# A change to a kernel

A Trainium2 kernel in raw Bass. Each change is traced through the code before it is run; then its result is given, and at the end why.

## The inputs

From the reference program:

~~~python
kernel_name = 'mk_adaln_ffn_d2_seqx_r4_fa6ca3'
~~~

The reference program's inputs, by name, type and shape:

~~~text
x: float32 [4, 512, 512]
cond_2048: float32 [4, 512]
L0_cond_W_ih: float32 [512, 1536]
L0_cond_W_hh: float32 [512, 1536]
L0_cond_b_ih: float32 [1536]
L0_cond_b_hh: float32 [1536]
L0_ffn_weight: float32 [512, 512]
L0_ffn_lora_A: float32 [8, 16, 512]
L0_ffn_lora_B: float32 [8, 512, 16]
L0_ffn_router_w: float32 [8, 512]
L1_ffn_gate_w: float32 [8, 512]
L1_ffn_gate_b: float32 [8]
L1_ffn_w1: float32 [8, 1024, 512]
L1_ffn_b1: float32 [8, 1024]
L1_ffn_w2: float32 [8, 512, 512]
L1_ffn_b2: float32 [8, 512]
~~~

## The kernel

This version passes the check below. Parts that the changes do not touch are left out, as marked.

~~~python
import numpy as np
import concourse.bass as bass
from concourse import mybir
from contextlib import ExitStack
F32 = mybir.dt.float32
F16 = mybir.dt.float16
I32 = mybir.dt.int32
U32 = mybir.dt.uint32
AX = mybir.AxisListType.X
ACT = mybir.ActivationFunctionType
ALU = mybir.AluOpType
B, T, D = 4, 512, 512
P = 128
K = D // P
TB = 64
NB = T // TB
N = B * TB
G3 = 3 * K
E = 8
RANK = 16
HALF = (K * 2 * D + K * D) // 2
UPW = K * 2 * D
WIDTH = 1024
PER = 5
CUTS = tuple(HALF * i // PER for i in range(PER + 1))
# ... lines 26 to 31 stand in the diff
FB = T // FT
FN = B * FT
NT = (2 * FN + E * (P - 1)) // P
SLOT = 6
HEAD = 29
TAIL = 9
EVEN, ODD = (NT + 1) // 2, NT // 2
assert NT == 15 and HEAD + NT * SLOT + TAIL == FT
PICKED, LAST_RING = 2, 4
HELD = 2
HELD_TURN = (8, 10)
HELD_AT = (NT - HELD) * P
def ring(f):
    return LAST_RING if f == FB - 1 else 2
def loads(f, j):
    if f < FB - 1:
        return f * (ODD if j % 2 else EVEN) + j // 2 + 1
# ... lines 49 to 118 left out
def adaln_ffn_kernel(nc, x, h0, grid, w_ih, w_hh, b_ih, b_hh, w_base, lora_a, lora_b, w_router,
                     w_gate, b_gate, w_moe, b1, b2, ident, sel_all, iota_e, iota_f, out):
    scratch = nc.dram_tensor("moe_split", (2 * E, P, 2, HALF), F16).ap()
    gates_in = nc.dram_tensor("gates_in", (NB, P, GIB), F32).ap()
    up_rows = nc.dram_tensor("up_rows", (2, 2 * K * E, P), F16).ap()
    x_rows = nc.dram_tensor("x_rows", (NT * P, 2 * D), F16).ap()
    y_rows = nc.dram_tensor("y_rows", (NT * P, D), F32).ap()
    ctx = ExitStack()
    with ctx:
        def sb(name, shape, dt):
            return ctx.enter_context(nc.sbuf_tensor(name, shape, dt))
# ... lines 130 to 133 left out
        whh = sb("whh", [P, 2, K, 3 * D], F16)
        wih = sb("wih", [P, 2, K, 3 * D], F16)
        wm = sb("wm", [P, 2, 2, 2, HALF], F16)
        wbase = sb("wbase", [P, 2, K, D], F16)
        wlr = sb("wlr", [P, 2, K, RW], F16)
        wlb = sb("wlb", [P, 2, D], F16)
        wgs = sb("wgs", [P, 2, K, E], F16)
        gm = sb("gm", [P, 2, B, K, D], F16)
        gi = sb("gi", [P, 2, G3, B, TB], F32)
        hxs = sb("hxs", [P, 2, 2, K, B, FT], F16)
        xr = sb("xr", [P, K, B, FT], F32)
        x1 = sb("x1", [P, K, B, FT], F32)
        x1s = sb("x1s", [P, 2, K, B, FT], F16)
        brow = sb("brow", [P, 2, 2 * D], F16)
        b2w = sb("b2w", [RANKS, D], F16)
        mix = sb("mix", [P, B, RANKS], F16)
        mixt = sb("mixt", [RANKS, B, P], F16)
        bg = sb("bg", [P, E], F32)
        idt = sb("idt", [P, P], F32)
        id16 = sb("id16", [P, P], F16)
        tri = sb("tri", [P, P], F16)
        ones = sb("ones", [P, P], F16)
        ones_as = sb("ones_as", [P, P], F16)
        iote = sb("iote", [P, E], F32)
        iott = sb("iott", [P, 2 * E], F32)
        iotf = sb("iotf", [P, 2 * K], F32)
# ... lines 160 to 172 stand in the diff
        seq_h = sb("seq_h", [P, K * B, 2], F32)
        lg = sb("lg", [P, B, E], F32)
        top = sb("top", [P, B, E], F32)
        tix = sb("tix", [P, B, E], U32)
        tif = sb("tif", [P, B, 2], F32)
        tdf = sb("tdf", [P, B, 2], F32)
        tpr = sb("tpr", [P, 2, B, 2], F32)
        pick = sb("pick", [P, B, 2, E], F32)
        tw = sb("tw", [P, B, 2, E], F32)
        dense = sb("dense", [P, B, E], F32)
        both = sb("both", [P, B, E], F16)
        over = sb("over", [P, E, K], F32)
        full = sb("full", [P, K], F32)
        tiles = sb("tiles", [P, E], F32)
        last = sb("last", [P, E], F32)
        first = sb("first", [P, E], F32)
# ... lines 189 to 199 left out
        gws = sb("gws", [P, 2, B, K, E], F16)
        neg16 = sb("neg16", [P, P], F16)
        none = sb("none", [P, P], F16)
# ... lines 203 to 208 left out
        ring_w = [wm[:, 0], wm[:, 1],
                  whh[:, :, :, :].rearrange("p w k n -> p (w k n)").rearrange("p (a b n) -> p a b n", a=2, b=2),
                  gi[:, :, :, :, :].rearrange("p a m b t -> p (a m b t)").bitcast(F16).rearrange(
# ... lines 212 to 227 left out
        h_in = na[:, :, :].rearrange("p a o -> p (a o)")[:, 0:K * B]
# ... lines 229 to 237 left out
        gmt = [v.bitcast(F16).rearrange("p (a k n) -> p a k n", a=2, k=K) for v in
# ... lines 239 to 255 left out
        x2s = [unit(7 + b).rearrange("p (a n) -> p a n", a=2) for b in range(B)]
        axw = sig.rearrange("p (b e r) -> p b e r", b=B, e=E)
        axs = unit(4).rearrange("p (a n) -> p a n", a=2)
        got = [[xr_f[:, b * D:(b + 1) * D], x1s_f32[:, b * D:(b + 1) * D]] for b in range(B)]
        bank_g = [pb(f"bank_g{i}") for i in range(2)]
        bank = [pb(f"bank{i}") for i in range(4)]
        bank_l = [pb(f"bank_l{i}") for i in range(2)]
        turned = [bank_g[0], bank_g[1], bank_l[1], bank[3]]
        back = [bank, bank, [bank_l[0], bank_l[1], bank_l[0], bank_l[1]]]
        added = [bank[0], bank[1], bank_g[0], bank_g[1]]
        held_ps = [bk[:, :].bitcast(F16).rearrange("p (a b n) -> p a b n", a=2, b=B) for bk in bank_g]
        half_l = [bk[:, :].bitcast(F16).rearrange("p (a k n) -> p a k n", a=2, k=K) for bk in bank_l]
        bank_glu, bank_lin, bank_down = bank[0:3]
        bank_xt = bank[3][:, :].bitcast(F16).rearrange("p (a k n) -> p a k n", a=2, k=K)
        bank_yt = half_l[0]
        p_low = [bk[:, 0:2 * RW].rearrange("p (b c) -> p b c", c=RW) for bk in bank_l]
        p_log, p_rank = (bank_l[1][:, i * B * E:(i + 1) * B * E].rearrange("p (b e) -> p b e", e=E) for i in range(2))
# ... lines 273 to 289 stand in the diff
            const_in bias_in gate_bias_in h0_in bias_row_in b2_in mix_zero l0_in x_in grid_in block_in row_stored zeroed rows_zero
            setup_dve zero_set const_set warm wih_hi whh_hi b2_hi b1_mm b1_hi l0_hi wih_split whh_split b1_split b2_split l0_split moe_lo moe_hi
            bias_zero bi_sum bi_ready bias_hi bias_row h_hi h_new h_ready gates_mm now_in rz_pre n_pre rz_done n_done gru_chain h_kept
            x_hi x_split gi_mm gi_done grid_chain grid_a grid_r grid_hi
            gmt_mm gmt_out gw_mm gw_hi gw_split
            low_mm top_diff top_prob route_chain axw_done axt_mm mix_done mix_mm mix_out ax_hi ax_lo l0_mm x1_done x1_hi x1_lo
            sample_mm x2_hi x2_sub x2_lo gate_mm pick_done rank_mm slots_done eid_done hot_done scattered
            xt_mm xt_out up_mm sig_done lin_done y_done y_hi y_lo yt_mm yt_out down_mm d_out
            scaled combined back_mm final_done out_stored
            held_prob held_split held_mm held_out held_hi held_lo half_done none_set pick_half
        """.split()
        S = {n: sem(n) for n in names}
        stage_in = [sem("stage_in_a"), sem("stage_in_b")]
        stored = [sem("stored_a"), sem("stored_b")]
        gi_stored = [sem("gi_stored_a"), sem("gi_stored_b")]
        gi_in = [sem("gi_in_a"), sem("gi_in_b")]
        up_in = [sem(f"up_in_{i}") for i in range(LAST_RING)]
        down_in = [sem(f"down_in_{i}") for i in range(LAST_RING)]
        rows_in = [sem("rows_in_a"), sem("rows_in_b")]
        y_stored = [sem("y_stored_a"), sem("y_stored_b")]
        gathered = [sem(f"gathered_{b}") for b in range(B)]
        wih_in = [sem(f"wih_in_{part}") for part in ("r_a", "r_b", "z", "n")]
        whh_in = [sem(f"whh_in_{gate}") for gate in "rzn"]
        block = ctx.enter_context(nc.Block())
        GRU_CHAIN = 3
        def part_of(w, q):
            return w.rearrange("p (k n) -> p k n", k=K)[:, :, q * D:(q + 1) * D]
        def wih_part(v, c):
            q, k = ((0, slice(0, K // 2)), (0, slice(K // 2, K)), (1, slice(0, K)), (2, slice(0, K)))[c]
# ... lines 319 to 324 stand in the diff
            return slice(at % HALF, at % HALF + D)
        def weights(f, j):
            return ring_w[j % ring(f)]
        def uses(f, h, par):
            return f * (ODD if par else EVEN) + h
        @block.sync
        def _(sp):
            sp.dma_start(xv, x[0]).then_inc(S["x_in"], 16)
            for c in range(2):
                sp.dma_start(wih_part(wm32[0], c), wih_part(w_ih, c)).then_inc(wih_in[c], 16)
            for dst, src in ((bi[:, :], b_ih), (bh[:, :], b_hh)):
                sp.dma_start(dst, src).then_inc(S["gate_bias_in"], 16)
            for c in range(2, 4):
                sp.dma_start(wih_part(wm32[0], c), wih_part(w_ih, c)).then_inc(wih_in[c], 16)
            sp.dma_start(h_in, h0.rearrange("p k b -> p (k b)")).then_inc(S["h0_in"], 16)
            sp.wait_ge(S["bias_zero"], 1)
# ... lines 341 to 537 left out
            for j in range(NT):
                if 4 <= j + 2 < NT:
                    load_rows(f, j + 2)
                if j + LAST_RING < NT:
                    for n in range(K):
                        load_up(f, j + LAST_RING, n)
                if j and j + LAST_RING - 1 < NT and j + LAST_RING - 1 >= LAST_RING:
                    for n in range(2):
                        load_down(f, j + LAST_RING - 1, n)
                if 0 < j <= NT - HELD:
                    store_y(f, j - 1)
            store_last(f)
            sp.wait_ge(S["out_stored"], 16 * 2 * (FB - 1 + B))
        @block.tensor
        def _(pe):
            mm = nc.tensor.matmul
# ... lines 554 to 567 stand in the diff
                    pe.wait_ge(S["whh_split"], 3)
                for j in range(K):
                    mm(out_strip(1, j, P), bias_to[:, :], strip(bias_n[:, :], j), start=True, stop=False)
# ... lines 571 to 577 stand in the diff
                k, w, a = GI[j]
                if j == 0 and v * G3 + m >= len(bank):
                    pe.wait_ge(S["gi_done"], v * G3 + (m + 1 - len(bank)))
                b = slice(v * TB // 2, (v + 1) * TB // 2) if v < 2 else slice(0, TB)
                n = b.stop - b.start
                i = mm(bank[m % len(bank)][:, 0:B * n].rearrange("p (b t) -> p b t", b=B), wih[:, w, k, m * P:(m + 1) * P],
                       xs[x_of(v) % 2][:, a, k].rearrange("p (b t) -> p b t", b=B)[:, :, b],
                       start=(j == 0), stop=(j == len(GI) - 1))
                if j == len(GI) - 1:
                    i.then_inc(S["gi_mm"], 1)
            def low(f, half):
                for c in range(2):
                    for j, (k, w, a) in enumerate(LOW):
                        i = mm(p_low[half][:, c], hxs[:, f % 2, a, k, half * 2 + c], wlr[:, w, k],
                               start=(j == 0), stop=(j == len(LOW) - 1))
                i.then_inc(S["low_mm"], 1)
            def base(f, lo, hi):
                for o, k, w, a in BASE[lo:hi]:
                    mm(bank[o][:, :], wbase[:, w, k, o * P:(o + 1) * P],
# ... lines 597 to 600 left out
            def clear(v):
                mm(v, none[:, :], wlb[:, 0], start=True, stop=False, skip_group_check=True)
            def early_base(f, lo, hi):
# ... lines 604 to 607 left out
                for o, k, w, a in EARLY_BASE[lo:hi]:
# ... lines 609 to 612 left out
                    mm(columns(bank[o][:, :], slice(0, EARLY)), wbase[:, w, k, o * P:(o + 1) * P],
                       hxs[:, f % 2, a, k, :, 0:EARLY], start=False, stop=False, skip_group_check=True)
            def late_base(f):
                for o, k, w, a in BASE:
                    mm(columns(bank[o][:, :], slice(EARLY, FT)), wbase[:, w, k, o * P:(o + 1) * P],
                       hxs[:, f % 2, a, k, :, EARLY:], start=False, stop=False, skip_group_check=True)
            def lora(f, o):
                for w, a in PARTS:
                    i = mm(bank[o][:, :], wlb[:, w, o * P:(o + 1) * P], axs[:, a],
                           start=False, stop=(a == 1), skip_group_check=True)
                i.then_inc(S["l0_mm"], 1)
            def sample(f, lo, hi):
                for b, k, w, a in SAMPLE[lo:hi]:
                    if (b, w, a) == (0, 0, 0):
                        pe.wait_ge(S["x1_lo"], f * K + k + 1)
                    i = mm(bank[b][:, :], x1s[:, a, k, b], gm[:, w, b, k],
# ... lines 629 to 631 left out
            def sub_hi(f, b):
                pe.wait_ge(S["x2_hi"], f * B + b + 1)
                mm(bank[b][:, :], neg16[:, :], x2s[b][:, 0], start=False, stop=True, skip_group_check=True
                   ).then_inc(S["x2_sub"], 1)
            def gate(f, b):
                if b == 0:
                    pe.wait_ge(S["x1_lo"], (f + 1) * K)
                for j, (k, w, a) in enumerate(LOW):
                    i = mm(p_log[:, b], x1s[:, a, k, b], gws[:, w, b, k], start=(j == 0), stop=(j == len(LOW) - 1))
                i.then_inc(S["gate_mm"], 1)
            def rank(f):
                pe.wait_ge(S["pick_done"], f + 1)
                for b in range(B):
                    for c in range(b + 1):
                        mm(p_rank[:, b], (tri if c == b else ones)[:, :], both[:, c], start=(c == 0), stop=(c == b))
                for c in range(B):
                    i = mm(p_count, ones[:, :], both[:, c], start=(c == 0), stop=(c == B - 1))
# ... lines 649 to 731 left out
            def add_held(f, i, b):
                if i == 0:
                    if b > 1:
                        pe.wait_ge(S["half_done"], b - 1)
                    mm(added[b][:, :], held_zero, held_t[0][:, 0].rearrange("p b n -> p (b n)"), start=True, stop=False,
                       skip_group_check=True)
                pe.wait_ge(S["held_lo"], i + 1)
                for k in range(K):
                    for w, a in PARTS:
                        r = mm(added[b][:, k * P:(k + 1) * P], held_y[i][:, a, k], held_t[i][:, w, b], start=False,
# ... lines 742 to 744 left out
            def turn_back(f, b, banks):
                pe.wait_ge(S["mix_out"], f + 1)
                pe.wait_ge(S["combined"], f * B + b + 1)
                for k in range(K):
                    nc.tensor.transpose(banks[b][:, k * P:(k + 1) * P], got[b][0][:, k * P:(k + 1) * P], idt[:, :])
                    r = mm(banks[b][:, k * P:(k + 1) * P], b2w[:, k * P:(k + 1) * P], mixt[:, b],
# ... lines 751 to 768 left out
            def pick_rows(f, j):
                pe.wait_ge(S["hot_done"], j + 1)
                for a in range(2):
# ... lines 772 to 774 left out
                    for k in range(K):
                        for b in range(B):
                            i = mm(bank_g[a][:, k * P:(k + 1) * P], x2s[b][:, a, k * P:(k + 1) * P], hot[:, j, b],
                                   start=(b == 0), stop=(b == B - 1))
                i.then_inc(S["xt_mm"], 1)
            def keep_busy(f, s):
                if s == min(IDLE):
                    pe.wait_ge(S["slots_done"], f + 1)
                for _ in range(IDLE.get(s, 0)):
                    mm(bank_l[1][:, :], id16[:, :], gm[:, 0, 0, 0], start=True, stop=True, skip_group_check=True)
# ... lines 785 to 793 left out
            def up(f, h, par, u):
# ... lines 795 to 799 left out
                for n in range(*UP_CUT[u]):
# ... lines 801 to 803 left out
                    if k is None:
                        mm(bk[:, :], ones_as[:, :], ring_b[j % ring(f)][:, half * D:(half + 1) * D],
                           start=False, stop=True).then_inc(S["up_mm"], 1)
                    else:
                        at = k * 2 * D + half * D
                        mm(bk[:, :], xgt[:, a, k], weights(f, j)[:, at // HALF, w, up_at(at)], start=(c == 0), stop=False)
# ... lines 810 to 815 left out
            def down(f, h, par, u):
# ... lines 817 to 824 left out
                for n in range(*DOWN_CUT[u]):
                    k, w, a = DOWN[n]
                    i = mm(bank_down[:, :], yt[:, a, k], weights(f, j)[:, 1, w, up_at(UPW + k * D)],
# ... lines 828 to 897 left out
            def gate_grid(b, k):
                pe.wait_ge(S["gmt_out"], (b + 1) * K)
                pe.wait_ge(S["l0_split"], 4)
                for n, (j, w, a) in enumerate(LOW):
                    i = mm(p_gw[:, b, k], gmt[j][:, a, k], wgs[:, w, j], start=(n == 0), stop=(n == len(LOW) - 1))
# ... lines 903 to 913 left out
            pe.wait_ge(S["bias_zero"], 4)
# ... lines 915 to 925 left out
                if s in GW_AT:
                    gate_grid(*GW_AT[s])
                if s == B1_AT:
                    nc.tensor.transpose(bank_l[1][0:2 * K * E, 0:P], b1s.rearrange("p e g k -> p (e g k)"), idt[:, :]
                                        ).then_inc(S["b1_mm"], 1)
            pe.wait_ge(S["l0_split"], 4)
            pe.wait_ge(S["gw_split"], 1)
            pe.wait_ge(S["const_set"], 1)
            pe.wait_ge(S["b2_in"], 16 * 3)
            for g in range(1, FB):
                blk(g, True)
            blk(FB, False)
        @block.scalar
        def _(act):
            def run(dst, src, func, **kw):
                return nc.scalar.activation(dst, src, func, **kw)
# ... lines 942 to 954 stand in the diff
            def gru(t, col):
                gru_rz(t)
                gru_n(t)
                if col is not None:
                    gates_now(t + 1, col)
            def gi_out(v, m):
                act.wait_ge(S["gi_mm"], v * G3 + (m + 1))
                if m % (G3 // 2) == 0 and v in (3, 4, 5, 7, 8):
                    act.wait_ge(gi_stored[m // (G3 // 2)], 16 * (v - 2 if v < 6 else v - 3))
                b = slice(v * TB // 2, (v + 1) * TB // 2) if v < 2 else slice(0, TB)
                n = b.stop - b.start
                run(gi[:, 1 if 1 < v < 6 else 0, m, :, b],
                    bank[m % len(bank)][:, 0:B * n].rearrange("p (b t) -> p b t", b=B), ACT.Identity, bias=bi[:, m:m + 1]).then_inc(S["gi_done"], 1)
            def x_hi(v):
                act.wait_ge(S["x_in"], x_of(v) * 16 + 16)
                if v > 2:
                    act.wait_ge(S["gi_mm"], v * G3 - G3)
                run(xs[x_of(v) % 2][:, 0], xv, ACT.Copy, scale=AS).then_inc(S["x_hi"], 1)
            def moe_hi(c):
# ... lines 974 to 979 left out
                run(wm[:, 1, q % 2, 0, lo:hi], wm32[0][:, q % 2 * HALF + lo:q % 2 * HALF + hi],
                    ACT.Copy, scale=WS).then_inc(S["moe_hi"], 1)
            def grid_abs(b, k):
                act.wait_ge(S["grid_chain"], b * GRID_CHAIN + 2)
                run(g_a, g_t, ACT.Abs, scale=-1.0, bias=iotf[:, k:k + 1]).then_inc(S["grid_a"], 1)
            def grid_hat(b, k):
# ... lines 986 to 990 left out
                run(g_r, g_a, ACT.Relu, scale=-WS, bias=ws_col[:, 0:1]).then_inc(S["grid_r"], 1)
                act.wait_ge(S["grid_r"], i + 1)
                run(gm[:, 0, b, k], g_r, ACT.Copy).then_inc(S["grid_hi"], 1)
            def grid_out(b, j):
# ... lines 995 to 997 left out
                run(gmt[j], half_l[0], ACT.Copy).then_inc(S["gmt_out"], 1)
            def l0_hi(q):
                act.wait_ge(S["l0_in"], (16, 32, 64, 96)[q])
                if q < 2:
                    run(wbase[:, 0, 2 * q:2 * q + 2].rearrange("p k n -> p (k n)"), stage_l0, ACT.Copy, scale=WS
                        ).then_inc(S["l0_hi"], 1)
                if q == 2:
                    run(wlr[:, 0, :, 0:P], stage_l0[:, 0:D].rearrange("p (k n) -> p k n", k=K), ACT.Copy, scale=WS)
                    run(wlb[:, 0], stage_l0[:, D:2 * D], ACT.Copy, scale=WS).then_inc(S["l0_hi"], 1)
                if q == 3:
                    run(wlr[:, 0, :, P:], stage_l0[:, 0:K * E].rearrange("p (k n) -> p k n", k=K), ACT.Copy, scale=WS)
                    run(wgs[:, 0], stage_l0[:, K * E:2 * K * E].rearrange("p (k n) -> p k n", k=K), ACT.Copy, scale=WS
                        ).then_inc(S["l0_hi"], 1)
            def prelude(s):
                v, at, n = visit(s)
                if s == 0:
                    act.wait_ge(S["const_in"], 16 * 3)
                    run(id16[:, :], idt[:, :], ACT.Copy)
                    run(neg16[:, :], idt[:, :], ACT.Copy, scale=-WS)
                if s == B2_AT:
                    act.wait_ge(S["bias_in"], 16 * 3)
                    run(b2_rows[:, 0], b2f, ACT.Copy).then_inc(S["b2_hi"], 1)
# ... lines 1020 to 1032 left out
                if s == GW_HI:
                    act.wait_ge(S["gw_mm"], B * K)
                    run(gws[:, 0], p_gw, ACT.Copy, scale=1 / WS).then_inc(S["gw_hi"], 1)
                if s + 1 in L0_AT:
                    l0_hi(L0_AT.index(s + 1))
                if s == B1_AT + 1:
                    act.wait_ge(S["b1_mm"], 1)
                    run(b1_rows[:, 0], bank_l[1][0:2 * K * E, 0:P], ACT.Copy, scale=WS).then_inc(S["b1_hi"], 1)
            def head(s, f):
                if s in (3, 17):
                    which = int(s == 17)
                    act.wait_ge(S["top_diff"], f * 2 + which + 1)
                    run(tpr[:, which], tdf[:, :, :], ACT.Sigmoid, scale=1 / PS).then_inc(S["top_prob"], 1)
                if s == 5 and f == FB - 1:
                    for half in range(2):
                        act.wait_ge(S["axt_mm"], f + half + 1)
                        cols = slice(half * 2 * P, (half + 1) * 2 * P)
                        run(axs[:, 0, cols], bank_l[half][:, 0:2 * P], ACT.Copy, scale=LORA_SCALE / WS).then_inc(S["ax_hi"], 1)
                if s == 5 and f < FB - 1:
                    act.wait_ge(S["axt_mm"], f + 1)
                    run(axs[:, 0], bank_l[0][:, :], ACT.Copy, scale=LORA_SCALE / WS).then_inc(S["ax_hi"], 1)
                if 8 <= s < 8 + K:
                    act.wait_ge(S["x1_done"], f * K + s - 7)
                    run(x1s[:, 0, s - 8], x1[:, s - 8], ACT.Copy, scale=AS).then_inc(S["x1_hi"], 1)
# ... lines 1057 to 1072 left out
            def mix_out(f):
                act.wait_ge(S["mix_mm"], f + 1)
                run(mixt[:, :, :], half_l[0][0:RANKS, 0], ACT.Copy).then_inc(S["mix_out"], 1)
            def y_held(f, i):
                act.wait_ge(S["down_mm"], f * NT + NT - HELD + i + 1)
                run(held_y[i][:, 0].rearrange("p b n -> p (b n)"), bank_down[:, :], ACT.Copy, scale=AS / PS
                    ).then_inc(S["held_hi"], 1)
            def held_out(i):
                act.wait_ge(S["held_mm"], i + 1)
                run(held_t[i], held_ps[i], ACT.Copy).then_inc(S["held_out"], 1)
            def last_end(f):
                def scaled(b):
                    act.wait_ge(gathered[b], (f + 1) * 32)
                    run(got[b][0], got[b][0], ACT.Copy, scale=kept_p[:, b, 0:1]).then_inc(S["scaled"], 1)
# ... lines 1087 to 1091 left out
            def x2_hi(f, b):
                act.wait_ge(S["sample_mm"], f * B + b + 1)
                run(x2s[b][:, 0], bank[b][:, :], ACT.Copy, scale=1 / WS).then_inc(S["x2_hi"], 1)
            def x2_lo(f, b):
                act.wait_ge(S["x2_sub"], f * B + b + 1)
                run(x2s[b][:, 1], bank[b][:, :], ACT.Copy, scale=1 / WS).then_inc(S["x2_lo"], 1)
            def rows_out(f, h, par):
                if f == FB - 1 and 2 * h + par < PICKED:
                    act.wait_ge(S["pick_half"], 2 * h + par + 1)
                    run(xgt[:, 0].rearrange("p k n -> p (k n)"), bank_g[0][:, :], ACT.Copy)
                    act.wait_ge(S["xt_mm"], f * NT + (2 * h + par) + 1)
                    run(xgt[:, 1].rearrange("p k n -> p (k n)"), bank_g[1][:, :], ACT.Copy).then_inc(S["xt_out"], 1)
                else:
                    act.wait_ge(S["xt_mm"], f * NT + (2 * h + par) + 1)
                    run(xgt, bank_xt, ACT.Copy).then_inc(S["xt_out"], 1)
            def down_out(f, h, par):
                act.wait_ge(S["down_mm"], f * NT + (2 * h + par) + 1)
                act.wait_ge(y_stored[par], 16 * (uses(f, h, par) + 1))
                run(yo[par], bank_down[:, :], ACT.Copy, scale=1 / PS).then_inc(S["d_out"], 1)
            def slot(f, h, par, u, first=False, more=True):
                j = 2 * h + par
                if u == 1:
                    act.wait_ge(S["up_mm"], 2 * (f * NT + j) + 1)
                    run(sig, bank_glu[:, :], ACT.Sigmoid, scale=1.702 / PS).then_inc(S["sig_done"], 1)
# ... lines 1116 to 1120 left out
                if u == 4:
                    act.wait_ge(S["y_done"], f * NT + j + 1)
                    run(ys[:, 0], yf, ACT.Copy).then_inc(S["y_hi"], 1)
                if u == 5:
# ... lines 1125 to 1129 left out
                    run(yt, bank_yt, ACT.Copy).then_inc(S["yt_out"], 1)
                    if f == FB - 1 and j in HELD_TURN:
                        held_out(HELD_TURN.index(j))
            def end(f, i):
                if i == 1:
                    down_out(f, NT // 2, 0)
                if 4 <= i < 4 + B:
                    b = i - 4
                    act.wait_ge(gathered[b], (f + 1) * 32)
                    run(got[b][0], got[b][0], ACT.Copy, scale=tpr[:, 1, b, 0:1]).then_inc(S["scaled"], 1)
# ... lines 1140 to 1171 left out
            run(warm, warm, ACT.Sigmoid)
            def wih_hi(c):
                act.wait_ge(wih_in[c], 16)
                run(wih_part(wih[:, 0].rearrange("p k n -> p (k n)"), c), wih_part(wm32[0], c), ACT.Copy,
                    scale=WS).then_inc(S["wih_hi"], 1)
            def whh_hi(q):
                act.wait_ge(whh_in[q], 16)
                run(part_of(whh[:, 0].rearrange("p k n -> p (k n)"), q), part_of(wm32[1], q), ACT.Copy,
                    scale=WS).then_inc(S["whh_hi"], 1)
# ... lines 1181 to 1194 left out
            act.wait_ge(S["bias_zero"], 2)
            run(bias_n[0:2 * 32], bias_f, ACT.Copy, scale=WS).then_inc(S["bias_hi"], 1)
# ... lines 1197 to 1207 left out
                gru(s, None if ends else s + 1)
                prelude(s)
                if ends:
                    act.wait_ge(S["gi_done"], 6 * G3 if s + 1 == TB else NV * G3)
                    gates_now(s + 1, (s + 1) % FT)
            for g in range(1, FB):
                blk(g, True)
            blk(FB, False)
        @block.vector
        def _(dve):
            V = nc.vector
            tt_, ts_, stt_ = V.tensor_tensor, V.tensor_scalar, V.scalar_tensor_tensor
            def gru(t):
                n = [0]
                def link(i):
                    n[0] += 1
# ... lines 1224 to 1232 stand in the diff
                V.tensor_tensor_scan(pairs["na"], pairs["r"], pairs["seq_n"], 0.0, ALU.mult, ALU.add
                                     ).then_inc(S["n_pre"], 1)
                tt_(seq_h[:, :, 1:2], z_new, hh[:, :, 1:2], ALU.mult)
                link(ts_(omz[:, :, 1:2], z_new, -AS, AS, ALU.mult, ALU.add))
                dve.wait_ge(S["n_done"], t + 1)
                V.tensor_tensor_scan(early_scan, pairs["omz"], pairs["seq_h"], 0.0, ALU.mult, ALU.add
                                     ).then_inc(S["h_hi"], 1)
                V.tensor_tensor_scan(pairs["hh"], pairs["omz"], pairs["seq_h"], 0.0, ALU.mult, ALU.add
                                     ).then_inc(S["h_new"], 1)
                dve.wait_ge(S["h_hi"], t + 2)
                dve.wait_ge(S["h_kept"], t + 1)
                V.tensor_copy(hs_hi, early_hi)
                dve.wait_ge(S["h_new"], t + 1)
                tt_(hs_lo, hh[:, :, 1], early_hi, ALU.subtract).then_inc(S["h_ready"], 1)
            def x_lo(v, q):
                dve.wait_ge(S["x_hi"], x_of(v) + 1)
                k = slice(2 * q, 2 * q + 2)
                i = stt_(xs[x_of(v) % 2][:, 1, k], xv[:, k], AS, xs[x_of(v) % 2][:, 0, k], ALU.mult, ALU.subtract)
# ... lines 1251 to 1276 left out
            def grid_op(b, j):
# ... lines 1278 to 1281 left out
                if j == 0:
                    i = ts_(g_t, g_in, 1.0, 0.5 * (D - 1), ALU.add, ALU.mult)
# ... lines 1284 to 1289 left out
            def prelude(s):
# ... lines 1291 to 1297 left out
                if s == 0:
                    dve.wait_ge(S["bias_in"], 16 * 3)
                    step(ts_(b1s[:, :, 1], b1s[:, :, 1], 1.0, None, ALU.add))
                    step(ts_(bg[:, :], bg[:, :], PS, None, ALU.mult))
# ... lines 1302 to 1304 left out
                if s == TRI_AT:
                    dve.wait_ge(S["const_set"], 1)
                    step(V.tensor_tensor_scan(tri[:, :], ones[:, :], idt[:, :], 0.0, ALU.mult, ALU.add))
# ... lines 1308 to 1321 left out
            def link(i):
                linked[0] += 1
                i.then_inc(S["route_chain"], 1)
                dve.wait_ge(S["route_chain"], linked[0])
            def route_a(which, f):
                if which:
                    dve.wait_ge(S["gate_mm"], f * B + B)
                    link(tt_(lg[:, :, :], p_log, bg[:, :].unsqueeze(1).to_broadcast([P, B, E]), ALU.add))
                else:
                    dve.wait_ge(S["low_mm"], f * 2 + 2)
                    V.tensor_copy(lg[:, 0:2], p_low[0][:, :, P:])
                    link(V.tensor_copy(lg[:, 2:4], p_low[1][:, :, P:]))
                for b in range(B):
                    i = V.max(top[:, b], lg[:, b])
                link(i)
            def route_b():
                for b in range(B):
                    i = V.max_index(tix[:, b], top[:, b], lg[:, b])
                tt_(tdf[:, :, 0:1], top[:, :, 0:1], top[:, :, 1:2], ALU.subtract)
                tt_(tdf[:, :, 1:2], top[:, :, 1:2], top[:, :, 0:1], ALU.subtract).then_inc(S["top_diff"], 1)
                link(i)
                link(V.tensor_copy(tif[:, :, :], tix[:, :, 0:2]))
            def route_c():
                link(tt_(pick[:, :, :, :], iote[:, :].unsqueeze(1).unsqueeze(1).to_broadcast([P, B, 2, E]),
                         tif[:, :, :].unsqueeze(3).to_broadcast([P, B, 2, E]), ALU.is_equal))
            def x1_sum(f, o):
# ... lines 1348 to 1352 left out
                stt_(x1[:, o].rearrange("p b t -> p (b t)"), bank[o][:, :], 1 / PS,
                     xr[:, o].rearrange("p b t -> p (b t)"), ALU.mult, ALU.add).then_inc(S["x1_done"], 1)
            def x1_low(f, o):
                dve.wait_ge(S["x1_hi"], f * K + o + 1)
                stt_(x1s[:, 1, o].rearrange("p b t -> p (b t)"), x1[:, o].rearrange("p b t -> p (b t)"), AS,
                     x1s[:, 0, o].rearrange("p b t -> p (b t)"), ALU.mult, ALU.subtract).then_inc(S["x1_lo"], 1)
            def head(s, f):
# ... lines 1360 to 1363 left out
                if s == 3:
                    route_c()
                    dve.wait_ge(S["top_prob"], f * 2 + 1)
                    link(tt_(tw[:, :, :, :], pick[:, :, :, :], tpr[:, 0].unsqueeze(3).to_broadcast([P, B, 2, E]), ALU.mult))
                    link(tt_(dense[:, :, :], tw[:, :, 0], tw[:, :, 1], ALU.add))
                if s == 4:
                    for q in range(2):
                        tt_(axw[:, 2 * q:2 * q + 2], p_low[q][:, :, 0:P].rearrange("p b (e r) -> p b e r", e=E),
                            dense[:, 2 * q:2 * q + 2].unsqueeze(3).to_broadcast([P, 2, E, RANK]), ALU.mult
# ... lines 1373 to 1388 left out
                if s == 14 and f == FB - 1:
                    link(V.tensor_tensor_scan(count, ones[:, :], ones[:, :], 0.0, ALU.mult, ALU.add))
                if s == 17:
                    route_c()
                    tt_(both[:, :, :], pick[:, :, 0], pick[:, :, 1], ALU.add).then_inc(S["pick_done"], 1)
                if s == 18:
                    dve.wait_ge(S["rank_mm"], f + 1)
                    link(tt_(over[:, :, :], p_count.unsqueeze(2).to_broadcast([P, E, K]),
                             full[:, :].unsqueeze(1).to_broadcast([P, E, K]), ALU.is_gt))
                    tt_(place[:, :, :], p_rank, own_at[:, :].unsqueeze(1).to_broadcast([P, B, E]), ALU.add)
                    link(V.tensor_reduce(tiles[:, :], over[:, :, :], AX, ALU.add))
                    link(V.tensor_tensor_scan(last[:, :], ones[:, 0:E], tiles[:, :], 0.0, ALU.mult, ALU.add))
                    link(tt_(first[:, :], last[:, :], tiles[:, :], ALU.subtract))
                if s == 19:
                    link(stt_(beyond[:, :], first[:, :], float(P), over_at[:, :], ALU.mult, ALU.add))
                    link(stt_(past[:, :, :], p_rank, float(P), beyond[:, :].unsqueeze(1).to_broadcast([P, B, E]),
                              ALU.is_ge, ALU.mult))
                    link(tt_(place[:, :, :], place[:, :, :], past[:, :, :], ALU.add))
                    link(tt_(tw[:, :, :, :], pick[:, :, :, :], place[:, :, :].unsqueeze(2).to_broadcast([P, B, 2, E]),
                             ALU.mult))
                    link(V.tensor_reduce(slot_f[:, :, :], tw[:, :, :, :], AX, ALU.add))
                    V.tensor_copy(slot_u[:, :, :], slot_f[:, :, :]).then_inc(S["slots_done"], 1)
                if s == 20 and f == FB - 1:
                    for j in range(PICKED):
                        link(ts_(in_tile[:, j], slot_f[:, :, :], 1.0 - P * j, None, ALU.add))
                        link(tt_(equal, count.unsqueeze(1).unsqueeze(1).to_broadcast([P, B, 2, P]),
                                 in_tile[:, j].unsqueeze(3).to_broadcast([P, B, 2, P]), ALU.is_equal))
                        tt_(hot[:, j], equal[:, :, 0], equal[:, :, 1], ALU.add).then_inc(S["hot_done"], 1)
                        dve.wait_ge(S["hot_done"], j + 1)
                if s == 21:
                    link(tt_(upto[:, :, :], last[:, :].unsqueeze(1).to_broadcast([P, 2 * E, E]),
                             iott[:, :].unsqueeze(2).to_broadcast([P, 2 * E, E]), ALU.is_le))
                    link(V.tensor_reduce(eid_f[:, :], upto[:, :, :], AX, ALU.add))
                    ts_(eid[:, :], eid_f[:, :], float(E - 1), None, ALU.min).then_inc(S["eid_done"], 1)
                if s == 22:
                    dve.wait_ge(S["top_prob"], f * 2 + 2)
                    link(tt_(tw[:, :, :, :], pick[:, :, :, :], tpr[:, 1].unsqueeze(3).to_broadcast([P, B, 2, E]), ALU.mult))
                    link(tt_(dense[:, :, :], tw[:, :, 0], tw[:, :, 1], ALU.add))
                if s == 23:
# ... lines 1428 to 1430 left out
                    link(V.tensor_copy(parts[:, :, 0:2], dense[:, :, :].unsqueeze(2).to_broadcast([P, B, 2, E])))
                    tt_(parts[:, :, 2], dense[:, :, :], parts[:, :, 0], ALU.subtract).then_inc(S["mix_done"], 1)
            def slot(f, h, par, u):
# ... lines 1434 to 1438 left out
                if u == 3:
                    dve.wait_ge(S["lin_done"], f * NT + j + 1)
                    stt_(yf, bank_glu[:, :], AS / (PS * PS), sig, ALU.mult, ALU.mult).then_inc(S["y_done"], 1)
# ... lines 1442 to 1446 left out
            def last_slot(f, j):
                if j == 0:
                    V.memset(held_zero, 0.0)
                    for i in range(HELD):
                        ts_(beyond_at[:, i], slot_f[:, :, :], float(HELD_AT + i * P), None, ALU.is_ge)
                    link(ts_(slot_c, slot_f[:, :, :], float(HELD_AT - 1), None, ALU.min))
                if j == 1:
                    link(tt_(held_p, beyond_at, tpr[:, 1].unsqueeze(1).to_broadcast([P, HELD, B, 2]), ALU.mult))
                    tt_(kept_p, tpr[:, 1], held_p[:, 0], ALU.subtract).then_inc(S["held_prob"], 1)
                    dve.wait_ge(S["held_prob"], 1)
                    link(tt_(held_p[:, 0], held_p[:, 0], held_p[:, 1], ALU.subtract))
                if j == 2:
                    link(tt_(held_q, held_p[:, :, :, 0], held_p[:, :, :, 1], ALU.add))
                    link(V.tensor_copy(held_h[:, 0], held_q))
                    link(tt_(held_h[:, 1], held_q, held_h[:, 0], ALU.subtract))
                if j in (3, 5):
                    i = j // 2 - 1
                    link(ts_(in_tile[:, i], slot_f[:, :, :], 1.0 - (HELD_AT + i * P), None, ALU.add))
                    link(tt_(equal, count.unsqueeze(1).unsqueeze(1).to_broadcast([P, B, 2, P]),
                             in_tile[:, i].unsqueeze(3).to_broadcast([P, B, 2, P]), ALU.is_equal))
                if j in (4, 6):
                    i = j // 2 - 2
                    link(tt_(held_hot, equal[:, :, 0], equal[:, :, 1], ALU.add))
                    for a in range(2):
                        r = tt_(held_s[i][:, a], held_hot, held_h[:, a, i].unsqueeze(2).to_broadcast([P, B, P]), ALU.mult)
# ... lines 1472 to 1475 left out
            def y_held(i):
                dve.wait_ge(S["held_hi"], i + 1)
                stt_(held_y[i][:, 1].rearrange("p b n -> p (b n)"), bank_down[:, :], AS / PS,
                     held_y[i][:, 0].rearrange("p b n -> p (b n)"), ALU.mult, ALU.subtract).then_inc(S["held_lo"], 1)
            def last_end(f):
                def combine(b):
                    dve.wait_ge(S["scaled"], f * B + b + 1)
                    stt_(got[b][0], got[b][1], kept_p[:, b, 1:2], got[b][0], ALU.mult, ALU.add
                         ).then_inc(S["combined"], 1)
                def add_back(b):
                    dve.wait_ge(S["back_mm"], f * B + b + 1)
                    tt_(x1[:, :, b], turned[b][:, :].rearrange("p (k t) -> p k t", k=K), x1[:, :, b], ALU.add
                        ).then_inc(S["half_done"], 1)
                def add_held(b):
                    dve.wait_ge(S["held_mm"], HELD + b + 1)
                    dve.wait_ge(S["half_done"], b + 1)
                    stt_(x1[:, :, b], added[b][:, :].rearrange("p (k t) -> p k t", k=K), 1 / AS, x1[:, :, b],
                         ALU.mult, ALU.add).then_inc(S["final_done"], 1)
# ... lines 1494 to 1506 left out
            def end(f, i):
                if i >= 5:
                    b = i - 5
                    dve.wait_ge(S["back_mm"], f * B + b + 1)
                    tt_(x1[:, :, b], back[f][b][:, :].rearrange("p (k t) -> p k t", k=K), x1[:, :, b], ALU.add
                        ).then_inc(S["final_done"], 1)
                if 4 <= i < 4 + B:
                    b = i - 4
                    dve.wait_ge(S["scaled"], f * B + b + 1)
                    stt_(got[b][0], got[b][1], tpr[:, 1, b, 1:2], got[b][0], ALU.mult, ALU.add
# ... lines 1517 to 1553 left out
            def whh_lo(q):
                dve.wait_ge(S["whh_hi"], q + 1)
                stt_(part_of(whh[:, 1].rearrange("p k n -> p (k n)"), q), part_of(wm32[1], q), WS,
                     part_of(whh[:, 0].rearrange("p k n -> p (k n)"), q), ALU.mult, ALU.subtract
                     ).then_inc(S["whh_split"], 1)
            for clean in (rz, omz):
                step(V.memset(clean[:, :, :], 0.0))
            step(V.memset(hh[:, :, :], 0.0))
            for clean in (hs, hs_early):
                step(V.memset(clean[:, :, :], 0.0))
            step(V.memset(rz[:, 0:K * B, 1:GROUP - 1], 1.0))
            step(V.memset(ws_col[:, :], WS))
# ... lines 1566 to 1570 left out
            step(ts_(hh[:, :, 1:2], h_in.unsqueeze(2), AS, None, ALU.mult))
            step(V.tensor_copy(early_hi, hh[:, :, 1]))
            V.tensor_copy(hs_hi, early_hi).then_inc(S["h_hi"], 1)
            tt_(hs_lo, hh[:, :, 1], early_hi, ALU.subtract).then_inc(S["h_ready"], 1)
# ... lines 1575 to 1587 left out
        def _(pool):
            Q = nc.gpsimd
            def keep(t, par, col):
                pool.wait_ge(S["h_ready"], t + 2)
                Q.tensor_copy(hxs[:, par, :, :, :, col].rearrange("p s k b -> p s (k b)"), hs_new
                              ).then_inc(S["h_kept"], 1)
            def scatter(f, b):
# ... lines 1595 to 1598 left out
                for c in range(2):
                    Q.indirect_dma_start(x_rows, bass.IndirectOffsetOnAxis(ap=slot_u[:, b, c:c + 1], axis=0),
                                         unit(7 + b), None).then_inc(S["scattered"], 16)
            def gather(f, b):
# ... lines 1603 to 1609 left out
                for c in range(2):
                    Q.indirect_dma_start(got[b][c], None, y_rows,
                                         bass.IndirectOffsetOnAxis(ap=at[:, b, c:c + 1], axis=0)
                                         ).then_inc(gathered[b], 16)
            def blk(g, gru_on):
# ... lines 1615 to 1623 left out
                            keep(s + g * FT, g % 2, s)
                end = HEAD + NT * SLOT
                steps(0, 20)
                if f == FB - 2:
                    pool.wait_ge(S["l0_mm"], (f + 1) * K)
                    Q.memset(spare_rows[:, 0:4 * D], 0.0).then_inc(S["rows_zero"], 1)
                for b in range(B):
                    steps(20 + b, 21 + b)
                    scatter(f, b)
                steps(20 + B, end + 2)
                for b in range(B):
                    steps(end + 2 + b, end + 3 + b)
                    gather(f, b)
                steps(end + 2 + B, FT)
            Q.memset(warm, 0.0).then_inc(S["warm"], 1)
            Q.memset(bias_f, 0.0).then_inc(S["bias_zero"], 1)
# ... lines 1640 to 1646 stand in the diff
            Q.tensor_scalar(bi[:, :], bi[:, :], PS, None, ALU.mult).then_inc(S["bi_ready"], 1)
            for n in ("h_kept", "d_out"):
                Q.sem_inc(S[n], 1)
            for s in y_stored:
                Q.sem_inc(s, 16)
            Q.memset(zeros, 0.0).then_inc(S["zero_set"], 1)
            Q.memset(b2w[:, :], 0.0)
            Q.memset(mix[:, :, :], 0.0).then_inc(S["mix_zero"], 1)
            Q.memset(none[:, :], 0.0).then_inc(S["none_set"], 1)
            for const, value in ((ones, 1.0), (ones_as, AS)):
                Q.memset(const[:, :], value)
            pool.wait_ge(S["const_in"], 16 * 3)
            Q.tensor_copy(iott[:, 0:E], iote[:, :])
            Q.tensor_scalar(iott[:, E:], iote[:, :], float(E), None, ALU.add)
            Q.tensor_scalar(full[:, :], iote[:, 0:K], float(P), float(P), ALU.mult, ALU.add)
            Q.tensor_scalar(own_at[:, :], iote[:, :], float(P), None, ALU.mult)
            Q.tensor_scalar(over_at[:, :], iote[:, :], -float(P), float(P * (E - 1)), ALU.mult, ALU.add
                            ).then_inc(S["const_set"], 1)
            for s in range(FT):
                keep(s, 0, s)
                if s == FT - 8:
                    pool.wait_ge(S["row_stored"], 16 * 2)
                    pool.wait_ge(S["b2_in"], 16 * 3)
                    Q.memset(brow[:, :, :].rearrange("p i n -> p (i n)"), 0.0).then_inc(S["rows_zero"], 1)
# ... lines 1671 to 1673 left out
def kernel(**inputs):
# ... lines 1675 to 1680 left out
    def rows(w):
# ... lines 1682 to 1687 left out
    arrays = {
# ... lines 1689 to 1691 left out
        "w_ih": rows(a["L0_cond_W_ih"]).reshape(P, -1),
        "w_hh": rows(a["L0_cond_W_hh"]).reshape(P, -1),
        "b_ih": a["L0_cond_b_ih"].reshape(G3, P).T,
        "b_hh": a["L0_cond_b_hh"].reshape(G3, P).T,
        "w_base": rows(a["L0_ffn_weight"].T).reshape(P, -1),
        "lora_a": rows(a["L0_ffn_lora_A"].reshape(E * RANK, D).T).reshape(P, -1),
        "lora_b": a["L0_ffn_lora_B"].transpose(0, 2, 1).reshape(E * RANK, D),
        "w_router": rows(a["L0_ffn_router_w"].T),
        "w_gate": rows(a["L1_ffn_gate_w"].T),
# ... lines 1701 to 1716 left out
    got = _np.asarray(r.results[0]["out"])
    return _np.ascontiguousarray(got.reshape(NB, P, K, B, TB).transpose(3, 0, 4, 2, 1).reshape(B, T, D))
~~~

## The check

Each version is built for the chip and then run in the instruction-level simulator with its race detector on. The run must end, and the outputs must be finite and agree with the reference within bounds. A version can fail by a data race, a semaphore race, a deadlock, NaN or inf, wrong values, a read of memory that it has not written, or a refusal by the build. The simulator fills memory that was never written with NaN and refuses most reads of bytes that still belong to an earlier tile.

## Change 1, to the kernel above

~~~diff
--- before.py
+++ after.py
@@ -26,6 +26,9 @@
 GIB = G3 * N
 LORA_SCALE = 32.0 / RANK
 GROUP = 3
+SETS = 2
+CHUNKS = 2 * K // SETS
+SET_COLS = 2 * D // SETS
 AS, WS = 16.0, 64.0
 PS = AS * WS
 FT = P
@@ -160,13 +163,13 @@
         bi = sb("bi", [P, G3], F32)
         bh = sb("bh", [P, G3], F32)
         hh = sb("hh", [P, K * B, 2], F32)
-        hs = sb("hs", [P, K * B, 8], F16)
-        hs_early = sb("hs_early", [P, K * B, 8], F16)
-        xt = sb("xt", [P, 2 * K, 64], F32)
+        hs = sb("hs", [P, K * B, 16], F16)
+        hs_early = sb("hs_early", [P, K * B, 16], F16)
+        xt = sb("xt", [P, CHUNKS, 64], F32)
         bias_to = sb("bias_to", [P, 8 * B], F16)
         bias_n = sb("bias_n", [P, D], F16)
         xt_n = sb("xt_n", [P, 4, K * B, GROUP], F32)
-        pre = sb("pre", [P, 2 * K, B], F32)
+        pre = sb("pre", [P, CHUNKS, B, SETS], F32)
         rz = sb("rz", [P, 2 * K * B, GROUP], F32)
         na = sb("na", [P, K * B, GROUP], F32)
         omz = sb("omz", [P, K * B, 2], F32)
@@ -273,17 +276,19 @@
         p_count = bank_l[1][:, 2 * B * E:(2 * B + 1) * E]
         p_gw = bank_l[1][:, 2 * P:2 * P + B * K * E].rearrange("p (b k e) -> p b k e", b=B, k=K)
         h = hh[:, :, 1:2].rearrange("p (k b) o -> p k (b o)", b=B)
-        hs_cols, early_cols = (v[:, :, :].rearrange("p g i -> p (g i)") for v in (hs, hs_early))
-        hs_new = hs[:, :, :].rearrange("p g i -> p i g")[:, 4:6]
+        early_cols = hs_early[:, :, :].rearrange("p g i -> p (g i)")
+        hs_new = hs[:, :, :].rearrange("p g i -> p i g")[:, 8:10]
         hs_hi, hs_lo = hs_new[:, 0], hs_new[:, 1]
-        early_scan = early_cols.rearrange("p (c s) -> p s c", s=4)[:, 0]
-        early_hi = hs_early[:, :, 4]
-        ext = xt[:, :, 9:16 * B:16]
-        rows = xt[:, :, :].rearrange("p m (c o) -> p m c o", o=2)[:, :, :, 0]
-        terms = xt[:, :, :].rearrange("p m (b i) -> p m b i", i=16)[:, :, :, 8:11]
+        early_scan = early_cols.rearrange("p (c s) -> p s c", s=8)[:, 0]
+        early_hi = hs_early[:, :, 8]
+        ext = xt[:, :, :].rearrange("p g (b q i) -> p q g b i", b=B, i=4)[:, 0:SETS, :, :, 1]
+        rows = xt[:, :, :].rearrange("p g (c o) -> p g c o", o=2)[:, :, :, 0]
+        terms = xt[:, :, :].rearrange("p g (b q i) -> p (g b) q i", b=B, i=4)[:, :, 0:SETS, 0:3]
         rows_n = xt_n[:, :, :, 0:2].rearrange("p q g s -> p g q s")
-        seq_n = xt_n[:, 2]
-        r_new, z_new, n_new = rz[:, :, GROUP - 1:GROUP], rz[:, K * B:, GROUP - 1:GROUP], na[:, :, GROUP - 1:GROUP]
+        seq_n = xt_n[:, 0]
+        pre_sets = pre[:, :, :, :].rearrange("p g b q -> p q (g b)")
+        rz_new = rz[:, :, GROUP - 1:GROUP].rearrange("p (q g) o -> p q (g o)", q=SETS)
+        z_new, n_new = rz[:, K * B:, GROUP - 1:GROUP], na[:, :, GROUP - 1:GROUP]
         pairs = {n: v[:, :, :].rearrange("p a o -> p (a o)") for n, v in
                  (("r", rz[:, 0:K * B]), ("seq_n", seq_n), ("na", na), ("omz", omz), ("seq_h", seq_h), ("hh", hh))}
         names = """
@@ -319,6 +324,10 @@
             return part_of(v, q)[:, k]
         def strip(v, j):
             return v.rearrange("p (g j c) -> p j g c", j=K, c=32)[:, j]
+        def state(v, k, q):
+            return v[:, k * B:(k + 1) * B, 8 - 2 * q:16 - 2 * q]
+        def of_set(w, k, q):
+            return whh[:, w, k, q * SET_COLS:(q + 1) * SET_COLS]
         def out_strip(i, j, n):
             return bank_g[i][32 * j:32 * j + 32, 0:n].rearrange("p (g c) -> p g c", c=32)
         def up_at(at):
@@ -554,14 +563,16 @@
             def gru(t):
                 pe.wait_ge(S["h_hi"], t + 1)
                 for k in range(K):
-                    for j in range(K):
-                        mm(out_strip(0, j, 2 * P), early_cols[:, 8 * B * k:8 * B * (k + 1)],
-                           strip(whh[:, 1, k, 0:2 * D], j), start=(k == 0), stop=False)
+                    for q in range(SETS):
+                        for j in range(K):
+                            mm(out_strip(0, j, SET_COLS // 4), state(hs_early, k, q), strip(of_set(1, k, q), j),
+                               start=(k == 0 and q == 0), stop=False)
                 pe.wait_ge(S["h_ready"], t + 1)
                 for k in range(K):
-                    for j in range(K):
-                        i = mm(out_strip(0, j, 2 * P), hs_cols[:, 8 * B * k:8 * B * (k + 1)],
-                               strip(whh[:, 0, k, 0:2 * D], j), start=False, stop=(k == K - 1))
+                    for q in range(SETS):
+                        for j in range(K):
+                            i = mm(out_strip(0, j, SET_COLS // 4), state(hs, k, q), strip(of_set(0, k, q), j),
+                                   start=False, stop=(k == K - 1 and q == SETS - 1))
                 i.then_inc(S["gates_mm"], 1)
                 if t == 0:
                     pe.wait_ge(S["bias_row"], 1)
@@ -571,7 +582,7 @@
                 for k in range(K):
                     for w in range(2):
                         for j in range(K):
-                            i = mm(out_strip(1, j, P), hs_cols[:, 8 * B * k:8 * B * (k + 1)],
+                            i = mm(out_strip(1, j, P), state(hs, k, 0),
                                    strip(whh[:, w, k, 2 * D:], j), start=False, stop=(k == K - 1 and w == 1))
                 i.then_inc(S["gates_mm"], 1)
             def gi_piece(v, m, j):
@@ -942,13 +953,12 @@
             def gates_now(t, col):
                 act.wait_ge(S["n_pre"], t)
                 now = gi[:, col // TB, :, :, col % TB:col % TB + 1]
-                run(ext.unsqueeze(3), now[:, 0:2 * K], ACT.Copy)
+                run(ext, now[:, 0:2 * K, :, 0].rearrange("p (q g) b -> p q g b", q=SETS), ACT.Copy)
                 run(seq_n[:, :, GROUP - 1:GROUP].rearrange("p (k b) o -> p k b o", b=B), now[:, 2 * K:], ACT.Copy
                     ).then_inc(S["now_in"], 1)
             def gru_rz(t):
                 act.wait_ge(S["rz_pre"], t + 1)
-                run(r_new.rearrange("p a o -> p (a o)"), pre[:, :, :].rearrange("p m b -> p (m b)"),
-                    ACT.Sigmoid, scale=1 / PS).then_inc(S["rz_done"], 1)
+                run(rz_new, pre_sets, ACT.Sigmoid, scale=1 / PS).then_inc(S["rz_done"], 1)
             def gru_n(t):
                 act.wait_ge(S["n_pre"], t + 1)
                 run(seq_h[:, :, 0:1], n_new, ACT.Tanh, scale=1 / PS).then_inc(S["n_done"], 1)
@@ -1224,9 +1234,10 @@
                     i.then_inc(S["gru_chain"], 1)
                     dve.wait_ge(S["gru_chain"], t * GRU_CHAIN + n[0])
                 dve.wait_ge(S["gates_mm"], t * 2 + 1)
-                link(V.transpose(rows, bank_g[0][:, 0:2 * P].rearrange("p (m c) -> p m c", c=32)))
+                link(V.transpose(rows, bank_g[0][:, 0:SET_COLS // 4].rearrange("p (g c) -> p g c", c=32)))
                 dve.wait_ge(S["now_in"], t + 1)
-                V.tensor_reduce(pre[:, :, :], terms, AX, ALU.add).then_inc(S["rz_pre"], 1)
+                V.tensor_reduce(pre[:, :, :, :].rearrange("p g b q -> p (g b) q"), terms, AX, ALU.add
+                                ).then_inc(S["rz_pre"], 1)
                 dve.wait_ge(S["gates_mm"], t * 2 + 2)
                 link(V.transpose(rows_n, bank_g[1][:, 0:P].rearrange("p (g q s) -> p g q s", q=4, s=2)))
                 dve.wait_ge(S["rz_done"], t + 1)
@@ -1640,7 +1651,7 @@
             Q.memset(bias_n[:, :], 0.0).then_inc(S["bias_zero"], 1)
             Q.memset(bias_to[:, :], 0.0).then_inc(S["bias_zero"], 1)
             pool.wait_ge(S["bias_zero"], 3)
-            Q.memset(bias_to[:, 4:8 * B:8], AS).then_inc(S["bias_zero"], 1)
+            Q.memset(bias_to[:, 0:8 * B:8], AS).then_inc(S["bias_zero"], 1)
             pool.wait_ge(S["gate_bias_in"], 16 * 2)
             Q.tensor_tensor(bi[:, 0:2 * K], bi[:, 0:2 * K], bh[:, 0:2 * K], ALU.add).then_inc(S["bi_sum"], 1)
             pool.wait_ge(S["bi_sum"], 1)
~~~

### Trace

1. Hunks in order.
- Constants: `SETS=2`, `CHUNKS=4`, `SET_COLS=512`.
- Buffers: `hs`/`hs_early` become [P,16,16] F16, `xt` [P,4,64], `pre` [P,4,4,2].
- Views: `hs_new`, `early_scan`, `early_hi`, `ext`, `rows`, `terms`, `seq_n`, `pre_sets`, `rz_new`; `hs_cols` and `r_new` go.
- Helpers: `state`, `of_set`.
- PE `gru`: r/z matmuls run in two sets into columns 0:128 of `bank_g[0]`; the n matmuls use `state(hs, k, 0)` into `bank_g[1]`.
- ACT: `gates_now` and `gru_rz` use the new views.
- DVE: the transpose and the reduce take new shapes; semaphore counts stay.
- Pool: AS goes to columns 0, 8, 16, 24 of `bias_to`.

2. Space. `hs` and `hs_early` grow 256 B each, `xt` shrinks 2048 to 1024 B, and `pre` stays 128 B. The net is 512 B less per partition, so there is no space fault.

3. Stationary operand. `state(v,k,q)` is `v[:, 4k:4k+4, 8-2q:16-2q]`. For q=0 it covers columns 8..15, with hi (8) at position 0 and lo (9) at 1. For q=1 it covers 6..13, with hi at position 2 and lo at 3. It holds 4×8 = 32 columns, which match the 32 output partitions of a strip. The first byte is 16 or 12 within a 32 B group, a multiple of the F16 size. The operand now has two free dims (step 16 count 4, step 1 count 8). The Trainium skill, on SBUF operands, gives an operand a start and step/count pairs for dims after the partition, so this pattern is expressible. 32 columns are inside the 128-column limit.

4. Moving operand. `of_set(w,k,q)` has 512 columns; `strip` makes g=4, c=32. The output `out_strip(0,j,128)` is [32,4,32]. Element (g,c) of strip j in set q is weight column 512q+128g+32j+c, so gate chunk m=4q+g. Shapes agree: 128 moving columns against 128 output columns. Every r/z column 0..1023 is met once per k and w.

5. Do both sets survive in the same PSUM columns? For each j, the matmul with k=0, q=0 has `start=True`; it clears bank × quadrant j and sets the bits of columns 0..127. The next in that quadrant, k=0 q=1, has `start=False` and adds. The Trainium skill, on PSUM, says the clearing covers only the written quadrants, so j=1's start does not disturb j=0. Set 0 puts values in rows 8b+0,1 and zeros in 8b+2..7; set 1 puts values in 8b+2,3. The zeros come from columns 6,7 and 10..15, cleared by `step(V.memset(clean[:, :, :], 0.0))` over the full new tensors. At k=3, q=1, j=3 of the second pass the last matmul carries `gates_mm`; `stop` falls at k=3, q=1. PE matmuls complete in program order, so one increment suffices.

6. Does the scan's intermediate value leak? `early_scan` takes positions 0,8,16,... of 256, 32 elements: column 0 of each group receives n, column 8 the new h. The operands `pairs["omz"]` and `pairs["seq_h"]` also have 32 elements. `state` reads columns 6..15 at most, so column 0 is never multiplied. Column 9 of `hs_early` stays zero, so the low-weight pass adds W_lo·hi in row 8b (or 8b+2) only. This closes it.

7. Transpose and terms. The input [P,4,32] gives, at partition 32j+c, chunk g, value r=8b+i, written at `xt[g, 2r]` = 16b+2i. Values i=0,1 land at 16b+0,2 and i=2,3 at 16b+4,6. `terms` reads 16b+4q+{0,1,2}: for q=0 it reads 0,1,2, for q=1 it reads 4,5,6. Positions 1 and 5 are `ext` (index 1 in each four). Every read byte therefore has a writer before `rz_pre`: the transpose through `link`, and ACT through `now_in`. Positions 3 and 7 are not read.

8. View merges. `terms` merges (g b): step 64 against 16×4, legal, giving [P,16,2,3]. The reduce output `pre` merged is [P,16,2]. `pre_sets` merges g step 8 with b step 2×4, giving [P,2,16]. `rz_new` has set step 48 and inner step 3, also [P,2,16]. Index q·16+g·4+b equals m·B+b, so set 0 is r in `rz[:,0:16]` and set 1 is z in `rz[:,16:]`, where `z_new` and `pairs["r"]` look. Everything is F32.

9. `gates_now`. The source `now[:, 0:8, :, 0]` becomes [P,2,4,4] in q,g,b with chunk 4q+g; `ext` is [P,2,4,4] in q,g,b. The orders agree. Both have three free dims, no more than the reduce's input.

10. The n gate. `state(hs,k,0)` gives hi in row 8b and lo in 8b+1. The bias uses `bias_to[:, 0:8*B:8]`, row 8b. `rows_n` splits the 128 transposed values into g=16, q=4, s=2; i=0,1 are q=0, s=0,1. `seq_n = xt_n[:, 0]` therefore holds hi+bias, lo, and the x term at slot 2. With `rz` slots 0, 1.0, r the scan gives r·(hi+lo)+x. The old q=2 selection matched old rows 4,5; all three places moved together.

11. Could the new schedule race? DVE overwrites `hs_early` and `hs` only after `wait_ge(gates_mm, t*2+2)`: at t=0 count 2, at t=1 count 4, at t=511 count 1024, so both PE groups have read them. Pool's copy of `hs_new` (columns 8:10) waits `h_ready` t+2, and DVE waits `h_kept` t+1. PE rewrites `bank_g[0]` for t+1 only after `h_hi` t+2, from a DVE op behind the transpose. ACT writes `ext` for t+1 after `n_pre` t+1, behind the reduce. ACT's read of `pre` precedes `rz_done`, which DVE awaits. No wait was lost.

12. First trip. `early_hi` (column 8) and `hs_hi`, `hs_lo` (8, 9) are filled by the init copies before `h_hi` and `h_ready` reach 1. The `whh_split` wait for r and z before `gru(0)` lies in left-out lines; the new reads cover the same r and z columns as the old ones, so the demand is unchanged. Whether left-out lines name `hs_cols` or `r_new` is not shown; every printed use has been replaced.

13. Weighing. No printed line yields a race, an unwritten read or a wrong index. The riskiest new access is the second set accumulating into the same 128 columns through a shifted window with a two-dim stationary pattern. The `start=(k == 0 and q == 0)` flag, the full memset of both state tensors and the `terms` positions 0..2 and 4..6 close it. The small remaining risk is the builder's view of that stationary pattern. The forecast is a pass.

Verdict before the run: it passes the check (chance of passing: 88 in 100).

### Result

The version was refused by the build.

~~~text
AssertionError: matmul: the stationary operand (lhsT) lowers to [[256, 128], [16, 4], [1, 8]], which must be a [K, M] pattern with exactly one free dimension (got 3 dims including the partition dim); slice or rearrange lhsT so its free dims merge (the compiler back end: "RHS AP can only have one free dimension")
  line 1726, in kernel: adaln_ffn_kernel(nc, *args, out)
  line 560, in adaln_ffn_kernel: @block.tensor
  line 928, in _: gru(s)
  line 568, in gru: mm(out_strip(0, j, SET_COLS // 4), state(hs_early, k, q), strip(of_set(1, k, q), j),
~~~

## Trying a fix

The message says that the `lhsT` of the first matmul in `gru` has free dims `[16, 4], [1, 8]`, and a stationary operand may have exactly one. `[256, 128]` is the partition dim: 16 groups of 16 columns. The line of `state` takes 8 columns from each of four groups, so steps 16 and 1 cannot merge. Step 3 took this pattern as legal. The calls on `hs` and the n gate's `state(hs, k, 0)` have the same slip. With `terms` and `seq_n` left as they are, a repair needs 32 evenly spaced columns per `k`, with set q at offsets `2*q` and `2*q + 1` in each eight. Groups of 8 with hi at column 4 give a contiguous window from `32*k + 4 - 2*q`. For `k = 3` it ends at 132 or 130, past 128, so a cleared seventeenth group is needed. Mending the layout and `state` mends all three calls.

~~~diff
--- before.py
+++ after.py
@@ -164,6 +164,6 @@
         bh = sb("bh", [P, G3], F32)
         hh = sb("hh", [P, K * B, 2], F32)
-        hs = sb("hs", [P, K * B, 16], F16)
-        hs_early = sb("hs_early", [P, K * B, 16], F16)
+        hs = sb("hs", [P, K * B + 1, 8], F16)
+        hs_early = sb("hs_early", [P, K * B + 1, 8], F16)
         xt = sb("xt", [P, CHUNKS, 64], F32)
         bias_to = sb("bias_to", [P, 8 * B], F16)
@@ -278,8 +278,8 @@
         h = hh[:, :, 1:2].rearrange("p (k b) o -> p k (b o)", b=B)
         early_cols = hs_early[:, :, :].rearrange("p g i -> p (g i)")
-        hs_new = hs[:, :, :].rearrange("p g i -> p i g")[:, 8:10]
+        hs_new = hs[:, 0:K * B, :].rearrange("p g i -> p i g")[:, 4:6]
         hs_hi, hs_lo = hs_new[:, 0], hs_new[:, 1]
-        early_scan = early_cols.rearrange("p (c s) -> p s c", s=8)[:, 0]
-        early_hi = hs_early[:, :, 8]
+        early_scan = early_cols[:, 0:8 * K * B].rearrange("p (c s) -> p s c", s=4)[:, 0]
+        early_hi = hs_early[:, 0:K * B, 4]
         ext = xt[:, :, :].rearrange("p g (b q i) -> p q g b i", b=B, i=4)[:, 0:SETS, :, :, 1]
         rows = xt[:, :, :].rearrange("p g (c o) -> p g c o", o=2)[:, :, :, 0]
@@ -326,5 +326,6 @@
             return v.rearrange("p (g j c) -> p j g c", j=K, c=32)[:, j]
         def state(v, k, q):
-            return v[:, k * B:(k + 1) * B, 8 - 2 * q:16 - 2 * q]
+            at = 8 * B * k + 4 - 2 * q
+            return v[:, :, :].rearrange("p g i -> p (g i)")[:, at:at + 8 * B]
         def of_set(w, k, q):
             return whh[:, w, k, q * SET_COLS:(q + 1) * SET_COLS]
~~~

Every `state` call now lowers to one free dim of 32 adjacent columns, and the full memsets clear the spare group. The new risk is the scan's n in column 0 of the next group: it lands in row 8b+4 for set 0 and 8b+6 for set 1, while `terms` reads only rows 8b to 8b+3. The scan still has 32 elements, and the two buffers shrink. A second build refusal or a left-out use of the old layout remains possible. Chance of passing: 86 in 100.

The patched version passed the check.

The run confirms that the build takes the contiguous windows and that the results agree; the patched version was not run on a chip. The patch cures the fault for the check and keeps both sets. It adds no wait and gives up no overlap. It gives up the 16-column groups, so the scan's n now reaches PSUM rows that `terms` skips. Four spare columns per buffer would do in place of eight. The run tested the hunks only together.

## Why change 1 failed

The build's message gives the rule that decides the case: all free dims of a matmul's stationary operand must merge into one. Before the change, groups were 8 columns wide and each operand took whole groups of the flattened view, `8 * B * k:8 * B * (k + 1)`. It was therefore one contiguous run, whatever the number of groups it spanned.

On a chip. The build refuses this version, so no program exists and nothing reaches a chip.

The trace in hindsight. Step 3 went wrong. It computed the exact pattern, "step 16 count 4, step 1 count 8", then accepted it from the Trainium skill's general account of operands as a start with step/count pairs. That account describes the encoding of engine operands, and the build's rule for lhsT is stricter. The 32-column count and the alignment were checked, but whether the free dims merge was not.

The removed lines gave a reason to stop: they passed `early_cols[:, 8 * B * k:8 * B * (k + 1)]` and `hs_cols[...]`, one contiguous run each, and the diff replaced them with a slice of a three-dim tensor. That showed a new kind of lhsT, though not the rule itself.

Step 13 named "the builder's view of that stationary pattern" as a small remaining risk, yet offered as closure the `start` flag, the memset and the `terms` positions. None of these bears on the pattern's shape. The row arithmetic of steps 7 and 10 still holds in the patched version. Step 6's argument that column 0 is never multiplied holds for the 16-column layout only; in the patched version the unread rows take its place.

To carry over. When a change alters how a matmul's lhsT is sliced, write out its step/count list and check that all free dims merge into one: between neighbouring dims with counts above 1, the outer step must equal the inner count times the inner step. A legal column count and start do not establish this.
